# A change to a kernel

A Trainium2 kernel in Tile for eight cores. Each change is traced through the code before it is run; then its result is given, and at the end why.

## The inputs

From the reference program:

~~~python
kernel_name = 'mk_decoder_postln_d1_seqx_r8_92580d'
~~~

The reference program's inputs, by name, type and shape, before any split over the cores:

~~~text
x: bfloat16 [32, 56, 128]
ctx_1024: bfloat16 [32, 1500, 128]
L0_attn_w_qkv: bfloat16 [128, 384]
L0_attn_proj_matrix: bfloat16 [16, 8, 32]
L0_attn_w_out: bfloat16 [128, 128]
L0_attn_b_out: bfloat16 [128]
L0_xattn_Wq: bfloat16 [128, 128]
L0_xattn_bq: bfloat16 [128]
L0_xattn_Wk: bfloat16 [128, 128]
L0_xattn_bk: bfloat16 [128]
L0_xattn_Wv: bfloat16 [128, 128]
L0_xattn_bv: bfloat16 [128]
L0_xattn_Wo: bfloat16 [128, 128]
L0_xattn_bo: bfloat16 [128]
L0_ffn_W1: bfloat16 [128, 512]
L0_ffn_b1: bfloat16 [512]
L0_ffn_quantum_phases: bfloat16 [512]
L0_ffn_quantum_weights_real: bfloat16 [512]
L0_ffn_quantum_weights_imag: bfloat16 [512]
L0_ffn_W2: bfloat16 [512, 128]
L0_ffn_b2: bfloat16 [128]
~~~

## The kernel

This version passes the check below. Parts that the changes do not touch are left out, as marked.

~~~python
import contextlib
import numpy as np
import ml_dtypes
import concourse.bass as bass
from concourse import mybir
BF = mybir.dt.bfloat16
F32 = mybir.dt.float32
ACT = mybir.ActivationFunctionType
ALU = mybir.AluOpType
ENG = mybir.EngineType
NQ = 56
NB = 4
KC = 125
NC = 12
TP = 2
EPS = 1e-5
MAGIC = 12582912.0
TWO_PI = float(2.0 * np.pi)
SCALE = float(1.0 / np.sqrt(8.0))
def input_shard_spec():
    core = ("core_a", "core_b", "hbm")
    return {"x": (core, None, None), "ctx_1024": (core, None, None)}
def _constants():
# ... lines 24 to 26 left out
    pmask = (p // 8 == np.arange(16)[None]).astype(np.float32)
    hmask = (p % 64 // 8 == np.arange(8)[None]).astype(np.float32)
    eps = np.float32(1e-8)
    parts = []
# ... lines 31 to 35 left out
    zep[0:3] = np.array(parts)[:, None]
    return np.concatenate([ident, kvmask, pmask, zep, hmask], 1).astype(ml_dtypes.bfloat16)
def _selections():
    m = np.arange(64)
    sel = np.zeros((128, 4, 64))
    for s in range(2):
        mine = m[m // 8 % 2 == s]
        sel[32 * (mine // 16) + mine % 16, s, mine] = 1
        sel[32 * (mine // 16) + 16 + mine % 16, 2 + s, mine] = 1
    return sel.reshape(128, 256).astype(ml_dtypes.bfloat16)
def kernel(tc, ins, outs):
# ... lines 47 to 51 left out
    with contextlib.ExitStack() as es:
        one = es.enter_context(tc.tile_pool(name="one", bufs=1))
        wk = es.enter_context(tc.tile_pool(name="wk", bufs=3))
        pp = es.enter_context(tc.tile_pool(name="pp", bufs=5))
        ps_o = es.enter_context(tc.tile_pool(name="ps_o", bufs=1, space=bass.MemoryType.PSUM))
        ps_m = es.enter_context(tc.tile_pool(name="ps_m", bufs=3, space=bass.MemoryType.PSUM))
        head = es.enter_context(contextlib.ExitStack())
        ps_h = head.enter_context(tc.tile_pool(name="ps_h", bufs=4, space=bass.MemoryType.PSUM))
        es.enter_context(tc.manual_schedule(engines={ENG.PE, ENG.Activation, ENG.DVE, ENG.Pool, ENG.SP}))
        tiles = []
        def mtile(shape, dtype, tag, name):
            tiles.append(name)
            return ps_m.tile(shape, dtype, tag=tag, name=name)
        def mm(o, l, r, start=True, stop=True, **kw):
            return nc.tensor.matmul(o, l, r, start=start, stop=stop, skip_group_check=True, **kw)
        def mmc(o, l, r, start=True, stop=True):
            m = l.shape[-1]
            for j in range(0, m, 32):
                e = min(j + 32, m)
                mm(o[j:e], l[:, j:e], r, start, stop)
        def vcopy(o, i):
            return nc.vector.tensor_copy(out=o, in_=i)
        def acopy(o, i):
            return nc.scalar.copy(out=o, in_=i)
        def flat(t):
            return t.rearrange("p a b -> p (a b)")
        xt = one.tile([128, 2, 128], BF, name="xt")
        nc.vector.memset(xt[:], 0.0)
        xv = x.rearrange("(a b) n d -> b n a d", b=2)
        csa = one.tile([128, 216], BF, name="csa")
        ident, kvmask, pmask = csa[:, 0:128], csa[:, 128:160], csa[:, 160:176]
        zep, hmask = csa[:, 176:208], csa[:, 208:216]
        wqkv = one.tile([128, 384], BF, name="wqkv")
        proj = one.tile([128, 32], BF, name="proj")
        wraw = one.tile([128, 4, 128], BF, name="wraw")
        wout = one.tile([128, 128], BF, name="wout")
        w1 = one.tile([128, 512], BF, name="w1")
        w2 = one.tile([128, 4, 128], BF, name="w2")
        rows = one.tile([32, 128], BF, name="rows")
        brow = one.tile([128, 3, 128], BF, name="brow")
        b1row = one.tile([128, 512], BF, name="b1row")
        nc.vector.memset(rows[:], 0.0)
        nc.vector.memset(brow[:], 0.0)
        KEY = [0, 0, 0, 4]
        cT = [one.tile([128, 1504], BF, name=f"cT{b}") for b in range(NB)]
        kT = [one.tile([128, 1500], BF, name=f"kT{b}") for b in range(NB)]
        wT = one.tile([128, 4, 128], BF, name="wT")
        wvT, wqT, woT, wkT = (wT[:, i, :] for i in range(4))
        vv = [one.tile([128, NC, 8, 32], BF, name=f"vv{b}") for b in range(NB)]
        va = [one.tile([128, 4, 64], BF, name=f"va{b}") for b in range(NB)]
        def rows_of(b):
            return slice(64 * (b % 2), 64 * (b % 2) + NQ)
        crows = ctx.rearrange("b k d -> (b k) d")
        def load_ctx(b, lo, hi):
            r = 1500 * b - KEY[b]
            nc.sync.dma_start_transpose(out=cT[b][:, lo:hi], in_=crows[r + lo:r + hi])
        def load_w(e, i, n):
            e.dma_start(out=wraw[:, i, :], in_=ins["L0_xattn_" + n][:, :])
        nc.scalar.preload_act_table_set("natural_log_exp_and_others")
        nc.sync.dma_start(out=csa[:], in_=ca[:, :])
        nc.sync.dma_start(out=xt[0:NQ], in_=xv[0])
        nc.gpsimd.dma_start(out=xt[64:64 + NQ], in_=xv[1])
        nc.gpsimd.dma_start(out=proj[:], in_=ins["L0_attn_proj_matrix"].rearrange("h d f -> (h d) f"))
        nc.sync.dma_start(out=wqkv[:], in_=ins["L0_attn_w_qkv"][:, :])
        load_w(nc.gpsimd, 3, "Wk")
        load_w(nc.gpsimd, 0, "Wv")
        load_w(nc.gpsimd, 1, "Wq")
        nc.gpsimd.dma_start(out=brow[0:1, 0, :], in_=ins["L0_attn_b_out"][None, :])
        nc.gpsimd.dma_start(out=rows[0:1, :], in_=ins["L0_xattn_bq"][None, :])
        load_ctx(0, 0, 752)
        load_ctx(0, 752, 1504)
        nc.sync.dma_start(out=wout[:], in_=ins["L0_attn_w_out"][:, :])
        nc.sync.dma_start(out=rows[1:2, :], in_=ins["L0_xattn_bv"][None, :])
        for i, n in enumerate(("quantum_phases", "quantum_weights_real", "quantum_weights_imag")):
            nc.sync.dma_start(out=rows[4 + 4 * i:8 + 4 * i, :], in_=ins["L0_ffn_" + n].rearrange("(c p) -> c p", p=128))
        load_ctx(1, 0, 1504)
        load_w(nc.sync, 2, "Wo")
        load_ctx(2, 0, 1504)
        load_ctx(3, 0, 1504)
        nc.sync.dma_start(out=brow[0:1, 1, :], in_=ins["L0_xattn_bo"][None, :])
        nc.sync.dma_start(out=brow[0:1, 2, :], in_=ins["L0_ffn_b2"][None, :])
        for b in range(4):
            nc.gpsimd.memset(vv[b][:, :, :, 16:32], 1.0)
        for b in (2, 3):
            nc.gpsimd.memset(va[b][:], 0.0)
            nc.gpsimd.memset(va[b][rows_of(b), :, 32:64], 1.0)
        nc.gpsimd.memset(b1row[:], 0.0)
        mhalf = one.tile([128, 1], F32, name="mhalf")
        nc.vector.memset(mhalf[:], -0.5)
        magic = one.tile([128, 1], F32, name="magic")
        nc.vector.memset(magic[:], MAGIC)
        epsc = one.tile([128, 1], F32, name="epsc")
        nc.vector.memset(epsc[:], EPS)
        ones = one.tile([128, 128], BF, name="ones")
        nc.vector.memset(ones[:], 1.0)
        for b in range(2):
            nc.vector.memset(va[b][:], 0.0)
            nc.vector.memset(va[b][rows_of(b), :, 32:64], 1.0)
        x1b = one.tile([128, 2, 128], BF, name="x1b")
        x2b = one.tile([128, 2, 128], BF, name="x2b")
        x2T = one.tile([128, 2, 128], BF, name="x2T")
        frac = one.tile([128, 2, 4, 128], F32, name="frac")
        ob = one.tile([128, 2, 128], BF, name="ob")
        mine = one.tile([128, 128], BF, name="mine")
        mine2 = one.tile([NQ, 128], BF, name="mine2")
        last = one.tile([NQ, 128], BF, name="last")
        got, got1, got2 = (one.tile([NQ // TP, 8, TP * 128], BF, name=f"got{b}") for b in range(3))
        hello = one.tile([NQ // TP, 8, TP * 2], BF, name="hello")
        gotl = one.tile([NQ // TP, 8, TP * 128], BF, name="gotl")
        nc.vector.memset(x1b[:], 0.0)
        pbd = one.tile([128, 16, 32], BF, name="pbd")
        vecs = one.tile([128, 32], F32, name="vecs")
        hmf, bqm = (one.tile([128, 8], F32, name=n) for n in ("hmf", "bqm"))
        qbd = [one.tile([128, 8, NQ], BF, name=f"qbd{b}") for b in range(NB)]
        ste = [one.tile([128, 9], F32, name=f"ste{i}") for i in range(4)]
        def rstd_eps(mv, sl):
            rs = wk.tile([128, 1], F32, tag="rs", name="rse")
            nc.gpsimd.tensor_tensor(out=rs[sl], in0=mv[sl, 1:2], in1=mhalf[sl], op=ALU.pow)
            return rs
        def rstd_of(mv, sl, on_act, name):
            rs = wk.tile([128, 1], F32, tag="rs", name="rs" + name)
            if on_act:
                nc.scalar.activation(out=rs[sl], in_=mv[sl, 1:2], func=ACT.Ln, bias=epsc[sl])
                nc.scalar.activation(out=rs[sl], in_=rs[sl], func=ACT.Exp, scale=-0.5)
            else:
                nc.gpsimd.tensor_scalar(out=rs[sl], in0=mv[sl, 1:2], scalar1=EPS, scalar2=None, op0=ALU.add)
                nc.gpsimd.tensor_tensor(out=rs[sl], in0=rs[sl], in1=mhalf[sl], op=ALU.pow)
            return rs
        def stats(r, sl, name):
            st = wk.tile([128, 6], F32, tag="st", name="st" + name)
            mv = wk.tile([128, 2], F32, tag="mv", name="mv" + name)
            nc.vector.bn_stats(out=st[sl], in_=r)
            nc.vector.bn_aggr(out=mv[sl], in_=st[sl])
            return mv
        def normed(o, py, sl, mv, rs):
            return nc.vector.tensor_scalar(out=o, in0=py, scalar1=mv[sl, 0:1], scalar2=rs[sl], op0=ALU.subtract, op1=ALU.mult)
        def transpose(o, i, col):
            k, m = i.shape[0], i.shape[-1]
            idn = ident[0:k, 0:k] if k == 128 or i.base_partition() == 0 else ident[64:64 + k, 64:64 + k]
            if not col:
                return nc.tensor.transpose(o, i, idn)
            for j in range(0, m, 32):
                e = min(j + 32, m)
                nc.tensor.transpose(o[j:e], i[:, j:e], idn)
        qf = [one.tile([128, 4, 128], BF, name=f"qf{a}") for a in range(2)]
        kfs = [None, None]
        def features(a, first):
            t_ = (lambda o, i: nc.tensor.transpose(o, i, ident)) if first else (lambda o, i: transpose(o, i, True))
            m_ = mm if first else mmc
            tile, tag = (ps_h.tile, "h") if first else (mtile, "m")
            px = tile([128, 128], BF, tag=tag, name="px")
            t_(px[:], xt[:, a, :])
            xT = wk.tile([128, 128], BF, tag="xT", name="xT")
            vcopy(xT[:], px[:])
            yield 70, 150, 0
            pq = tile([128, 2, 128], F32, tag=tag, name="pq")
            m_(pq[:, 0, :], wqkv[:, 128:256], xT[:])
            m_(pq[:, 1, :], wqkv[:, 0:128], xT[:])
            pv = tile([128, 128], F32, tag=tag, name="pv")
            m_(pv[:], xT[:], wqkv[:, 256:384])
            kqT = wk.tile([128, 2, 128], BF, tag="kqT", name="kqT")
            cp = acopy if first else vcopy
            cp(kqT[:], pq[:])
            for b in (2 * a, 2 * a + 1):
                s = rows_of(b)
                cp(va[b][s, :, 0:32], pv[s].rearrange("p (c j) -> p c j", c=4))
            yield 200, 750, 0
            ke = wk.tile([128, 512], BF, tag="ke", name="ke")
            kr = wk.tile([128, 512], BF, tag="kr", name="kr")
            qe = wk.tile([128, 4, 128], BF, tag="qe", name="qe")
            if first:
                pk = [ps_h.tile([128, 256], F32, tag="h", name="pk") for i in range(2)]
                for i in range(2):
                    mm(pk[i][:], kqT[:, 0, :], flat(pbd[:, 8 * i:8 * i + 8, :]))
            else:
                pk = tile([128, 512], F32, tag=tag, name="pk")
                m_(pk[:], kqT[:, 0, :], flat(pbd[:]))
                nc.scalar.activation(out=ke[:], in_=pk[:], func=ACT.Exp)
                yield 260, 0, 1500
                nc.vector.tensor_scalar(out=ke[:], in0=ke[:], scalar1=1.0, scalar2=None, op0=ALU.min)
                nc.vector.scalar_tensor_tensor(out=kr[:], in0=pk[:], scalar=1.0, in1=ke[:], op0=ALU.add, op1=ALU.max)
            pf = tile([128, 4, 128], F32, tag=tag, name="pf")
            for c in range(4):
                m_(pf[:, c, :], flat(pbd[:, 4 * c:4 * c + 4, :]), kqT[:, 1, :])
            if first:
                for i in range(2):
                    ci = slice(256 * i, 256 * i + 256)
                    nc.scalar.activation(out=ke[:, ci], in_=pk[i][:], func=ACT.Exp)
                    nc.vector.tensor_scalar(out=kr[:, ci], in0=pk[i][:], scalar1=0.0, scalar2=None, op0=ALU.max)
                nc.vector.tensor_scalar(out=ke[:], in0=ke[:], scalar1=1.0, scalar2=None, op0=ALU.min)
            ws = (slice(0, 64), slice(64, 128)) if first else (slice(0, 128),)
            for w in ws:
                nc.scalar.activation(out=qe[:, :, w], in_=pf[:, :, w], func=ACT.Exp)
            kfs[a] = (ke, kr) if first else (kr,)
            yield 270, 950, 600
            for w in ws:
                nc.vector.tensor_scalar(out=qe[:, :, w], in0=qe[:, :, w], scalar1=1.0, scalar2=None, op0=ALU.min)
                nc.vector.scalar_tensor_tensor(out=qf[a][:, :, w], in0=pf[:, :, w], scalar=1.0, in1=qe[:, :, w],
                                               op0=ALU.add, op1=ALU.max)
                yield 0, 950, 0
        def attend(b, first):
            a, h, sl = b // 2, 64 * (b % 2), rows_of(b)
            w = sl
            tile, tag = (ps_h.tile, "h") if first else (mtile, "m")
            m_ = mm if first else mmc
            pkv = tile([128, 8, 32], F32, tag=tag, name="pkv")
            for c in range(4):
                for i, f in enumerate(kfs[a]):
                    m_(flat(pkv[:, 2 * c:2 * c + 2, :]), f[:, 128 * c:128 * c + 128], va[b][:, c, :],
                       i == 0 and (not first or c == 0), i == len(kfs[a]) - 1)
            km = wk.tile([128, 8, 32], BF, tag="kvm", name="kvm")
            nc.vector.tensor_tensor(out=km[:], in0=pkv[:], in1=kvmask.unsqueeze(1).broadcast_to([128, 8, 32]),
                                    op=ALU.mult)
            yield 140, 340, 0
            pa = tile([128, 2, NQ], F32, tag=tag, name="pa")
            for c in range(4):
                mm(pa[32 * c:32 * c + 32, 1, :], zep, ones[:, 0:NQ], True, False)
            for t in (1, 0):
                for c in range(4):
                    mm(pa[32 * c:32 * c + 32, t, :], km[:, 2 * c + t, :], qf[a][:, c, w], False, True)
            zr = wk.tile([128, NQ], F32, tag="zr", name="zr")
            nc.vector.reciprocal(out=zr[:], in_=pa[:, 1, :])
            aT = wk.tile([128, NQ], BF, tag="aT", name="aT")
            nc.vector.tensor_tensor(out=aT[:], in0=pa[:, 0, :], in1=zr[:], op=ALU.mult)
            if first:
                py = tile([128, 128], F32, tag=tag, name="py")
                m_(py[sl], ones[:, 0:NQ], brow[:, 0, :], True, False)
                m_(py[sl], ident[:, sl], xt[:, a, :], False, False)
            yield 110, 680, 0
            if not first:
                py = tile([128, 128], F32, tag=tag, name="py")
                m_(py[sl], ones[:, 0:NQ], brow[:, 0, :], True, False)
                m_(py[sl], ident[:, sl], xt[:, a, :], False, False)
            m_(py[sl], aT[:], wout[:], False, True)
            mv = stats(py[sl], sl, "a")
            rs = rstd_of(mv, sl, first, "a")
            x1T = wk.tile([128, NQ], BF, tag="x1T", name="x1T")
            if first:
                yc = wk.tile([128, 128], BF, tag="yc", name="yca")
                dg = wk.tile([128, NQ], BF, tag="dg", name="dga")
                nc.vector.tensor_scalar(out=yc[sl], in0=py[sl], scalar1=mv[sl, 0:1], scalar2=None, op0=ALU.subtract)
                nc.vector.tensor_scalar(out=dg[sl], in0=ident[sl, sl], scalar1=rs[sl], scalar2=None, op0=ALU.mult)
                yield
                pt = tile([128, NQ], F32, tag=tag, name="pt")
                mm(pt[:], yc[sl], dg[sl])
                vcopy(x1T[:], pt[:])
                yield
                pq = [tile([128, NQ], F32, tag=tag, name=f"pq{i}") for i in range(2)]
                for i in (1, 0):
                    mm(pq[i][:], wqT, x1T[:])
                nc.vector.scalar_tensor_tensor(out=qbd[b][:, 0:5], in0=pq[0][:].unsqueeze(1).broadcast_to([128, 5, NQ]), scalar=vecs[:, 0:1],
                                               in1=hmask[:, 0:5].unsqueeze(2).broadcast_to([128, 5, NQ]), op0=ALU.add, op1=ALU.mult)
                for j in range(5, 8):
                    nc.scalar.activation(out=qbd[b][:, j], in_=pq[1][:], func=ACT.Identity, scale=hmf[:, j:j + 1], bias=bqm[:, j:j + 1])
                normed(x1b[sl, a, :], py[sl], sl, mv, rs)
                yield
                return
            yield 210, 400, 850
            normed(x1b[sl, a, :], py[sl], sl, mv, rs)
            yield 0, 320, 0
            pt = tile([128, 128], BF, tag=tag, name="pt")
            transpose(pt[:], x1b[:, a, :], True)
            vcopy(x1T[:], pt[:, sl])
            yield
            pq = tile([128, NQ], F32, tag=tag, name="pq")
            m_(pq[:], wqT, x1T[:])
            nc.vector.scalar_tensor_tensor(out=qbd[b][:], in0=pq[:].unsqueeze(1).broadcast_to([128, 8, NQ]), scalar=vecs[:, 0:1],
                                           in1=hmask.unsqueeze(2).broadcast_to([128, 8, NQ]), op0=ALU.add, op1=ALU.mult)
            yield
        def context(b, c):
            return cT[b][:, KEY[b] + KC * c:KEY[b] + KC * c + KC]
        def score(o, b, u, k, q, start=True, stop=True):
            h = slice(64 * u, 64 * u + 64)
            return mm(o, kT[b][h, k], flat(qbd[b][h, q]), start, stop)
        def keys(b, first):
            for g in range(3):
                p = (ps_h.tile if first else mtile)([128, 500], F32, tag="h" if first else "m", name="pk")
                (mm if first else mmc)(p[:], wkT, cT[b][:, KEY[b] + 500 * g:KEY[b] + 500 * g + 500])
                (acopy if first else vcopy)(kT[b][:, 500 * g:500 * g + 500], p[:])
                yield
        def values(b, first):
            for g in range(3):
                p = mtile([128, 4, 128], F32, tag="m", name="pvv")
                for c in range(4):
                    (mm if first else mmc)(p[:KC, c, :], context(b, 4 * g + c), wvT)
                (acopy if first else vcopy)(vv[b][:KC, 4 * g:4 * g + 4, :, 0:16],
                                            p[:KC].rearrange("k c (g d) -> k c g d", d=16))
                yield 270, 600, 0
        turnb = one.tile([128, 4, NQ], F32, name="turnb")
        recs = one.tile([128, 48 + NQ], F32, name="recs")
        nc.gpsimd.memset(recs[:], 1.0)
        cl = one.tile([128, 48 + NQ], F32, name="cl")
        good = one.tile([128, 48 + NQ], BF, name="good")
        def clip(w):
            nc.vector.tensor_scalar(out=cl[:, w], in0=recs[:, w], scalar1=1e25, scalar2=1e-25, op0=ALU.min, op1=ALU.max)
        def compare(w):
            nc.vector.tensor_tensor(out=good[:, w], in0=cl[:, w], in1=recs[:, w], op=ALU.is_equal)
        def after(b, po):
            a, h, sl = b // 2, 64 * (b % 2), rows_of(b)
            oc = wk.tile([128, 4, NQ], BF, tag="oc", name="oc")
            vcopy(flat(oc[:]), po)
            yield 0, 350, 0
            pot = mtile([128, 4, 4, 32], BF, tag="m", name="pot")
            for i in range(4):
                transpose(pot[sl, 2 * (i % 2) + i // 2].rearrange("p a b -> p (a b)"), oc[:, i, :], True)
# ... lines 357 to 359 left out
            for s in range(2):
                nc.vector.tensor_tensor(out=o5[:, :, :, s, :], in0=pot[sl, 2 * s:2 * s + 2, :, 8 * s:8 * s + 8],
                                        in1=rec[sl, 2 * s:2 * s + 2].unsqueeze(3).broadcast_to([NQ, 2, 4, 8]), op=ALU.mult)
            yield 270, 700, 0
            pt = mtile([128, 128], BF, tag="m", name="pto")
            transpose(pt[:], ob[:, a, :], True)
            oT = wk.tile([128, NQ], BF, tag="oT", name="oT")
            nc.vector.tensor_scalar(out=oT[:], in0=pt[:, sl], scalar1=vecs[:, 1:2], scalar2=None, op0=ALU.add)
            yield 70, 200, 0
            py = mtile([128, 128], F32, tag="m", name="pyx")
            m_ = mmc
            m_(py[sl], ones[:, 0:NQ], brow[:, 1, :], True, False)
            m_(py[sl], ident[:, sl], x1b[:, a, :], False, False)
            m_(py[sl], oT[:], woT, False, True)
# ... lines 374 to 377 left out
            yield 0, 320, 0
            pt = mtile([128, 128], BF, tag="m", name="ptx")
            transpose(pt[:], x2b[:, a, :], True)
            vcopy(x2T[:, a, sl], pt[:, sl])
            yield 70, 100, 0
            ph = mtile([128, 4, NQ], F32, tag="m", name="ph")
            for c in range(4):
                cs = slice(128 * c, 128 * c + 128)
                m_(ph[:, c, :], w1[:, cs], x2T[:, a, sl], True, True)
            t = wk.tile([128, 4, NQ], F32, tag="t", name="t")
            n = wk.tile([128, 4, NQ], F32, tag="n", name="n")
            e = nc.gpsimd
            nc.vector.scalar_tensor_tensor(out=t[:], in0=ph[:], scalar=0.1 / TWO_PI, in1=turnb[:], op0=ALU.mult, op1=ALU.add)
            e.tensor_scalar(out=n[:], in0=t[:], scalar1=MAGIC, scalar2=MAGIC, op0=ALU.add, op1=ALU.subtract)
            e.tensor_tensor(out=frac[:, a, :, sl], in0=t[:], in1=n[:], op=ALU.subtract)
            if b == 2:
# ... lines 394 to 396 left out
        def after_last(b, po):
            a, sl = b // 2, rows_of(b)
            oc = [wk.tile([128, 2, NQ], BF, tag=f"oc{r}", name=f"oc{r}") for r in range(2)]
            pv = po.rearrange("p (r s n) -> p r s n", r=2, s=2)
            vcopy(oc[0][:], pv[:, 0])
            vcopy(oc[1][:], pv[:, 1])
            py = ps_t.tile([128, 128], F32, tag="t", name="pyx")
            mm(py[sl], ones[:, 0:NQ], brow[:, 1, :], True, False)
            mm(py[sl], bvb[:], woT, False, False)
            mm(py[sl], ident[:, sl], x1b[:, a, :], False, False)
            yield
            pn = mtile([128, 2, NQ], F32, tag="m", name="pn")
            for r in range(2):
                for t in (1, 0):
# ... lines 411 to 415 left out
            oT = wk.tile([128, NQ], BF, tag="oT", name="oT")
            nc.vector.tensor_tensor(out=oT[:], in0=pn[:, 0, :], in1=rec, op=ALU.mult)
            yield
            mm(py[sl], oT[:], woT, False, True)
            nc.vector.bn_stats(out=ste[3][sl, 0:6], in_=py[sl])
            yield
            mv = wk.tile([128, 2], F32, tag="mv", name="mvx")
# ... lines 423 to 425 left out
            ph = [mtile([128, 2, NQ], F32, tag="m", name="ph0"), ps_o.tile([128, 512], F32, tag="o", name="ph1")[:, 0:2 * NQ].rearrange("p (c n) -> p c n", c=2)]
            for k in range(2):
                for i in range(2):
                    mm(ph[k][:], ident, turns[:, i, 2 * k:2 * k + 2].unsqueeze(2).broadcast_to([128, 2, NQ]), i == 0, False)
            yield
            yc = wk.tile([128, 128], BF, tag="yc", name="yc")
            dg = wk.tile([128, NQ], BF, tag="dg", name="dg")
            nc.vector.tensor_scalar(out=yc[sl], in0=py[sl], scalar1=mv[sl, 0:1], scalar2=None, op0=ALU.subtract)
            nc.vector.tensor_scalar(out=dg[sl], in0=ident[sl, sl], scalar1=rs[sl], scalar2=None, op0=ALU.mult)
            yield
            pt = mtile([128, NQ], F32, tag="m", name="ptx")
            mm(pt[:], yc[sl], dg[sl])
            vcopy(x2T[:, a, sl], pt[:])
            yield
            for c in range(4):
                mm(ph[c // 2][:, c % 2, :], w1s[:, 128 * c:128 * c + 128], x2T[:, a, sl], False, True)
            yield
            n = [wk.tile([128, 2, NQ], F32, tag=f"n{k}", name=f"n{k}") for k in range(2)]
            nc.vector.tensor_scalar(out=n[0][:], in0=ph[0][:], scalar1=MAGIC, scalar2=None, op0=ALU.add)
            nc.scalar.activation(out=n[1][:], in_=ph[1][:], func=ACT.Identity, bias=magic[:])
            nc.scalar.activation(out=x2b[sl, a, :], in_=yc[sl], func=ACT.Copy, scale=rs[sl])
            yield
            for k in range(2):
# ... lines 449 to 451 left out
        fl = one.tile([1, 1], mybir.dt.int32, name="fl")
        def count():
            clip(slice(48, 48 + NQ))
            yield
            compare(slice(48, 48 + NQ))
            yield
            pc = mtile([128, 48 + NQ], F32, tag="m", name="pc")
            mm(pc[0:1, :], ones[:, 0:1], good[:])
            yield
            nc.vector.tensor_reduce(out=fl[:], in_=pc[0:1, :], axis=mybir.AxisListType.X, op=ALU.min)
            yield
        pbm = one.tile([128, 896], BF, name="pbm")
        ocm = one.tile([128, 4, NQ], BF, name="ocm")
        mx = one.tile([112, 8, 3], F32, name="mx")
        mxs = one.tile([112, 8], F32, name="mxs")
        mxb = one.tile([112, 16], BF, name="mxb")
        hsel = one.tile([16, 8], BF, name="hsel")
        recm = one.tile([128, 4, 4], F32, name="recm")
        neg = one.tile([16, KC], BF, name="neg")
        bd = one.tile([16, 8, 112], BF, name="bd")
        oTm = one.tile([128, NQ], BF, name="oTm")
        stm = one.tile([128, 6], F32, name="stm")
        mvm = one.tile([128, 2], F32, name="mvm")
        rsm = one.tile([128, 1], F32, name="rsm")
        tm, nm = (one.tile([128, 4, NQ], F32, name=n) for n in ("tm", "nm"))
        def with_max():
            p0, p1, p2 = ps = [ps_t.tile([128, 512], F32, tag="t", name="pmx") for _ in range(3)]
            v, s, p, order = nc.vector, nc.scalar, nc.tensor, tc.alloc_semaphore("order")
            X = mybir.AxisListType.X
            used = [p0, p1, p2, pbm, ocm, mx, mxs, mxb, hsel, neg, bd, oTm, stm, mvm, rsm, tm, nm, csa, wT, w1, vecs, recm, ones,
                    brow, turnb, epsc, x1b, x2b, x2T, ob, frac] + qbd + kT + vv
            stages = []
            def on(e, *work):
                stages.append((e, work))
            def rowmax(b, h):
                hs = slice(64 * (h // 4), 64 * (h // 4) + 64)
                on(p, *[lambda g=g: mm(ps[g][:112, 0:500], flat(qbd[b][hs, 2 * (h % 4):2 * (h % 4) + 2]),
                                       kT[b][hs, 500 * g:500 * g + 500]) for g in range(3)])
                on(v, *[lambda g=g: v.tensor_reduce(out=mx[:, h, g:g + 1], in_=ps[g][:112, 0:500], axis=X, op=ALU.max)
                        for g in range(3)])
            def chunk_scores(b, c):
                for u in range(2):
                    score(ps[u][:KC, 0:448], b, u, slice(KC * c, KC * c + KC), slice(0, 8), True, False)
                    i = mm(ps[u][:KC, 0:448], neg[:], flat(bd[:, 4 * u:4 * u + 4]), False, True)
                return i
            def chunk(b, c):
                on(p, lambda: chunk_scores(b, c))
                on(s, *[lambda u=u: s.activation(out=pbm[:KC, 448 * u:448 * u + 448], in_=ps[u][:KC, 0:448], func=ACT.Exp, scale=SCALE)
                        for u in range(2)])
                on(p, lambda: products_av(b, c, p2, pbm))
            def row(b):
# ... lines 503 to 505 left out
                on(v, lambda: v.tensor_reduce(out=mxs[:], in_=mx[:], axis=X, op=ALU.max))
                on(v, lambda: vcopy(mxb[:, 0:8], mxs[:]))
                on(v, lambda: v.tensor_tensor(out=mxs[:], in0=mxs[:], in1=mxb[:, 0:8], op=ALU.subtract))
                on(v, lambda: vcopy(mxb[:, 8:16], mxs[:]))
                on(p, lambda: mm(p0[0:16, 0:112], mxb[:], ident[0:112, 0:112]))
                on(v, lambda: v.tensor_tensor(out=bd[:], in0=p0[0:16, 0:112].unsqueeze(1).broadcast_to([16, 8, 112]),
                                              in1=hsel.unsqueeze(2).broadcast_to([16, 8, 112]), op=ALU.mult))
                for c in range(NC):
                    chunk(b, c)
                on(v, lambda: vcopy(flat(ocm[:]), p2[:, 0:224]))
                pot = p0[:].rearrange("p (k j d) -> p k j d", k=4, j=4)
                at = [128 * (2 * (i % 2) + i // 2) for i in range(4)]
# ... lines 518 to 520 left out
                on(v, *[lambda i=i: v.tensor_tensor(out=o5[:, :, :, i, :], in0=pot[sl, 2 * i:2 * i + 2, :, 8 * i:8 * i + 8],
                                                    in1=recm[sl, 2 * i:2 * i + 2].unsqueeze(3).broadcast_to([NQ, 2, 4, 8]),
                                                    op=ALU.mult) for i in range(2)])
                on(p, lambda: mm(p1[:, 0:NQ], ob[sl, a, :], ident[sl, sl]))
                on(v, lambda: v.tensor_scalar(out=oTm[:], in0=p1[:, 0:NQ], scalar1=vecs[:, 1:2], scalar2=None, op0=ALU.add))
                on(p, lambda: mm(p0[sl, 0:128], ones[:, 0:NQ], brow[:, 1, :], True, False),
                   lambda: mm(p0[sl, 0:128], ident[:, sl], x1b[:, a, :], False, False),
                   lambda: mm(p0[sl, 0:128], oTm[:], woT, False, True))
                on(v, lambda: v.bn_stats(out=stm[sl], in_=p0[sl, 0:128]))
                on(v, lambda: v.bn_aggr(out=mvm[sl], in_=stm[sl]))
                on(s, lambda: s.activation(out=rsm[sl], in_=mvm[sl, 1:2], func=ACT.Ln, bias=epsc[sl]))
                on(s, lambda: s.activation(out=rsm[sl], in_=rsm[sl], func=ACT.Exp, scale=-0.5))
                on(v, lambda: normed(x2b[sl, a, :], p0[sl, 0:128], sl, mvm, rsm))
                on(p, lambda: mm(p1[:, 0:NQ], x2b[sl, a, :], ident[sl, sl]))
                on(v, lambda: vcopy(x2T[:, a, sl], p1[:, 0:NQ]))
                ph = p0[:, 0:4 * NQ].rearrange("p (c n) -> p c n", c=4)
                for c in range(4):
                    cs = slice(128 * c, 128 * c + 128)
                    on(p, lambda c=c, cs=cs: mm(ph[:, c, :], w1[:, cs], x2T[:, a, sl], True, True))
                on(v, lambda: v.scalar_tensor_tensor(out=tm[:], in0=ph, scalar=0.1 / TWO_PI, in1=turnb[:], op0=ALU.mult, op1=ALU.add))
                on(v, lambda: v.tensor_scalar(out=nm[:], in0=tm[:], scalar1=MAGIC, scalar2=MAGIC, op0=ALU.add, op1=ALU.subtract))
                on(v, lambda: v.tensor_tensor(out=frac[:, a, :, sl], in0=tm[:], in1=nm[:], op=ALU.subtract))
            on(v, lambda: v.memset(neg[:], -1.0))
            on(v, lambda: v.tensor_tensor(out=hsel[:], in0=ident[0:16, 0:8], in1=ident[0:16, 8:16], op=ALU.add))
            for b in range(NB):
                row(b)
            with tc.tile_critical(name="with_max", done={(order, len(stages)): used}):
                for k, (e, work) in enumerate(stages):
                    if k:
                        e.wait_ge(order, k)
# ... lines 551 to 553 left out
        turn = one.tile([128, 4], F32, name="turn")
        tmp = one.tile([128, 4], F32, name="tmp")
        sc = one.tile([128, 2, 4], F32, name="sc")
        wrs, wis = (one.tile([128, 4], F32, name=n) for n in ("wrs", "wis"))
        turns = one.tile([128, 2, 4], BF, name="turns")
        b1c = one.tile([128, 4], F32, name="b1c")
        sel = one.tile([128, 4, 64], BF, name="sel")
        w1s = one.tile([128, 512], BF, name="w1s")
        bvb = one.tile([128, NQ], BF, name="bvb")
        def phases():
            p = nc.gpsimd
            p.tensor_scalar(out=turn[:], in0=vecs[:, 4:8], scalar1=1.0 / TWO_PI, scalar2=None, op0=ALU.mult)
            p.tensor_scalar(out=tmp[:], in0=turn[:], scalar1=MAGIC, scalar2=MAGIC, op0=ALU.add, op1=ALU.subtract)
            p.tensor_tensor(out=sc[:, 0, :], in0=turn[:], in1=tmp[:], op=ALU.subtract)
            p.tensor_scalar(out=sc[:, 1, :], in0=sc[:, 0, :], scalar1=0.25, scalar2=None, op0=ALU.add)
            p.tensor_scalar(out=tmp[:], in0=sc[:, 1, :], scalar1=MAGIC, scalar2=MAGIC, op0=ALU.add, op1=ALU.subtract)
            p.tensor_tensor(out=sc[:, 1, :], in0=sc[:, 1, :], in1=tmp[:], op=ALU.subtract)
            p.tensor_scalar(out=tmp[:], in0=vecs[:, 12:16], scalar1=0.1, scalar2=None, op0=ALU.mult)
            p.tensor_tensor(out=wrs[:], in0=vecs[:, 8:12], in1=tmp[:], op=ALU.mult)
            p.tensor_tensor(out=wis[:], in0=vecs[:, 12:16], in1=tmp[:], op=ALU.mult)
        def biased():
            pb1 = mtile([128, 4], F32, tag="m", name="pb1")
            mmc(pb1[0:32, 0:1], w2[:, 3, 0:32], ones[:, 0:1])
            for c in range(4):
                mmc(pb1[:, c:c + 1], b1row[:, 128 * c:128 * c + 128], ones[:, 0:1])
            vcopy(b1c[:], pb1[:])
            nc.vector.tensor_scalar(out=w1s[:], in0=w1[:], scalar1=0.1 / TWO_PI, scalar2=None, op0=ALU.mult)
            vcopy(bvb[:], vecs[:, 1:2].broadcast_to([128, NQ]))
            p = nc.gpsimd
            p.tensor_scalar(out=b1c[:], in0=b1c[:], scalar1=0.1 / TWO_PI, scalar2=None, op0=ALU.mult)
            p.tensor_tensor(out=turn[:], in0=sc[:, 0, :], in1=b1c[:], op=ALU.add)
            p.tensor_copy(out=turnb[:], in_=turn[:].unsqueeze(2).broadcast_to([128, 4, NQ]))
            p.tensor_copy(out=turns[:, 0, :], in_=turn[:])
            p.tensor_tensor(out=turn[:], in0=turn[:], in1=turns[:, 0, :], op=ALU.subtract)
            p.tensor_copy(out=turns[:, 1, :], in_=turn[:])
            yield
        def load_vecs():
            pv = mtile([128, 32], BF, tag="m", name="pvec")
            nc.tensor.transpose(pv[:], rows[:], ident[0:32, 0:32])
            vcopy(vecs[:], pv[:])
            vcopy(hmf[:], hmask)
            nc.vector.tensor_scalar(out=bqm[:], in0=hmask, scalar1=vecs[:, 0:1], scalar2=None, op0=ALU.mult)
        junk = ps_o.tile([128, 512], F32, tag="o", name="junk")
        def warm(n):
            for _ in range(n):
                mm(junk[:, 0:64], ones[:], ones[:, 0:64])
        f0, s0, s1 = features(0, True), attend(0, True), attend(1, False)
        v0, k0 = values(0, True), keys(0, True)
        warm(40)
        next(f0)
        for i in range(2):
            hs = slice(8 * i, 8 * i + 8)
            nc.vector.tensor_tensor(
                out=pbd[:, hs], in0=proj[:].unsqueeze(1).broadcast_to([128, 8, 32]),
                in1=pmask[:, hs].unsqueeze(2).broadcast_to([128, 8, 32]), op=ALU.mult)
        warm(9)
        next(f0)
        warm(9)
        next(f0)
        for i, j in ((3, 4), (0, 2)):
            pw = mtile([128, 2, 128], BF, tag="m", name="pw")
            for k in range(i, j):
                nc.tensor.transpose(pw[:, k - i, :], wraw[:, k, :], ident)
            acopy(wT[:, i:j], pw[:, 0:j - i])
        next(f0)
        next(s0)
        next(k0)
        next(k0)
        next(s0)
        next(f0)
        next(k0)
        next(v0)
        load_vecs()
        next(s0)
        next(v0)
        next(v0)
        warm(12)
        next(s0)
        warm(8)
        next(s0)
        pw = mtile([128, 128], BF, tag="m", name="pwo")
        nc.tensor.transpose(pw[:], wraw[:, 2, :], ident)
        vcopy(woT, pw[:])
        phases()
        head.close()
        main = es.enter_context(contextlib.ExitStack())
        ps_s = main.enter_context(tc.tile_pool(name="ps_s", bufs=2, space=bass.MemoryType.PSUM, reuse_waits="tile"))
        AV_, S_, E_ = 223, 310, 800
        FEATURES = [(70, 150, 0, 1), (200, 750, 0, 2), (260, 0, 0, 1, 478), (270, 800, 0, 1, 478), (0, 820, 0, 0)]
        ATTEND = [(140, 340, 0, 1), (110, 680, 0, 1), (210, 400, 900, 1), (0, 320, 0, 0), (70, 100, 0, 1), (30, 560, 0, 1)]
        KEYS = [(260, 585, 0, 1)] * 3
        VALUES = [(270, 600, 0, 1)] * 3
        AFTER = [(0, 350, 0, 0), (270, 700, 0, 1), (70, 200, 0, 1), (210, 400, 900, 1), (0, 320, 0, 0), (70, 100, 0, 1),
                 (130, 320, 0, 1)]
        side = []
        clock = {"pe": 0, "dve": 0, "act": 0, "start": 0}
        free = [0, 0, 0]
        FAR = 10 ** 9
        def add(g, costs, dls, ready=0):
            side.append({"g": g, "c": list(costs), "d": list(dls), "t": ready, "held": []})
        def begin(e):
            t = max(clock["pe"], e["t"])
            n = e["c"][0][3]
            return max(t, sorted(free)[n - 1]) if n else t
# ... lines 658 to 683 left out
        def step():
            clock["start"] = max(clock["act"], clock["pe"] + 190)
            clock["act"] = clock["start"] + E_
            clock["pe"] += AV_
            while True:
                end = max(clock["act"], clock["start"] + E_) - 190 - S_ + 40
                able = [e for e in side if begin(e) + e["c"][0][0] <= end]
                if not able:
                    break
                part(min(able, key=lambda e: e["d"][0]))
        def scores(prev):
            clock["pe"] = max(clock["pe"], prev + 60) + S_
        def finish(i):
            while True:
                due = [e for e in side if e["d"][0] <= i]
                if not due:
                    break
                part(min(due, key=lambda e: begin(e)))
        def by(last, n, gap=1.0):
            return [last - gap * (n - 1 - i) for i in range(n)]
        def both(f, *more):
            yield from f
            for m in more:
                add(*m, clock["dve"])
        def clears():
            for t in (ob, x2b):
# ... lines 710 to 720 left out
            yield
        nc.sync.dma_start(out=b1row[0:1, :], in_=ins["L0_ffn_b1"][None, :])
        nc.sync.dma_start(out=w1[:], in_=ins["L0_ffn_W1"][:, :])
        nc.sync.dma_start(out=w2[:], in_=ins["L0_ffn_W2"].rearrange("(c p) d -> p c d", p=128))
        nc.gpsimd.dma_start(out=flat(sel[:]), in_=cb[:, :])
        add(s1, ATTEND, by(11, 6))
        add(keys(1, False), KEYS, (10, 14, 18))
        add(biased(), [(20, 500, 0, 1)], (21,), 12000)
        add(values(1, False), VALUES, (13, 17, 21))
        add(clears(), [(0, 300, 0, 0)] * 3, (11, 12, 20))
        add(both(features(1, False), (attend(2, False), ATTEND, by(22, 6, 1.3)), (attend(3, False), ATTEND, by(34, 6, 1.5))),
            FEATURES, by(12, 5))
        for b in (2, 3):
            add(values(b, False), VALUES, [12 * b + k for k in (1, 5, 9)])
            add(keys(b, False), KEYS, [12 * b + k for k in (-2, 2, 6)])
        pend = []
        cur = [None]
        def products_av(b, c, po, pt_):
            for r in range(2):
                for j in range(4):
                    g = 4 * r + j
                    i = mm(po[32 * j:32 * j + 32, 112 * r:112 * r + 112], vv[b][:KC, c, g, :], pt_[:KC, 112 * g:112 * g + 112],
                       c == 0 and r == 0, c == NC - 1)
            return i
        def flush():
            b, c, pt_ = pend.pop(0)
            if c == 0:
                cur[0] = ps_o.tile([128, 512], F32, tag="o", name=f"po{b}")
            po = cur[0][:, 0:224]
            products_av(b, c, po, pt_)
            if b == NB - 1 and c > 2:
                mm(cur[0][0:32, 384:512], ones[:, 0:32], ones[:], False, True)
            if c == NC - 1 and b < NB - 1:
                g = after(b, po)
                add(g, AFTER, by(12 * b + 26, 7, 1.5), clock["pe"] + 190)
        for b in range(NB):
            for c in range(NC):
                finish(12 * b + c)
                s = ps_s.tile([128, 2, 512], F32, tag="s", name="s")
                pb = pp.tile([128, 896], BF, tag="p", name="p")
# ... lines 761 to 763 left out
                nc.scalar.activation(out=pb[:KC].rearrange("p (u k) -> p u k", u=2), in_=s[:KC, :, 0:448],
                                     func=ACT.Exp, scale=SCALE)
                pend.append((b, c, pb))
                if len(pend) > 2:
# ... lines 768 to 774 left out
        ps_t = es.enter_context(tc.tile_pool(name="ps_t", bufs=4, space=bass.MemoryType.PSUM, reuse_waits="tile"))
        sn = one.tile([128, 2, 4], F32, name="sn")
        av = one.tile([128, 4], F32, name="av")
        dA = one.tile([128, 4, 128], BF, name="dA")
        sb = one.tile([128, 2, 4, 128], BF, name="sb")
        def sines(a, w, c=slice(0, 4), scale=TWO_PI):
            nc.scalar.activation(out=sb[:, a, c, w], in_=frac[:, a, c, w], func=ACT.Sin, scale=scale)
        def ffn(a, w, o, st, tile, tag, parts):
            n = w.stop - w.start
            sl = slice(0, n)
            k = 4 // parts
            pz = [ps_t.tile([128, k, n], F32, tag="t", name="pz") for _ in range(parts)]
            for c in range(4):
                cs = slice(128 * c, 128 * c + 128)
                mm(pz[c // k][:, c % k, :], b1row[:, cs], ones[:, 0:n], c % k == 0, False)
                mm(pz[c // k][:, c % k, :], w1[:, cs], x2T[:, a, w], False, False)
            yield
            ab = wk.tile([128, 4, 128], BF, tag="ab", name="ab")
# ... lines 793 to 805 left out
            mv = wk.tile([128, 2], F32, tag="mv", name="mve")
# ... lines 807 to 813 left out
        def broadcast(k, o, i):
            return cc.remote_dma_broadcast_einops(o, i, remote_sem=cc.sems[k], repeat="R (q t) f -> S q R (t f)", sizes={"t": TP})
        ov = out.rearrange("(r a b) (q t) d -> b a q r (t d)", a=2, b=2, t=TP)
        pace = one.tile([1, 1], F32, name="pace")
        def store(e, b, i):
            e.dma_start(out=ov[b % 2, b // 2], in_=i)
# ... lines 820 to 824 left out
        def forwards(tile, tag):
            return (ffn(0, w0, mine[:], ste[0], tile, tag, 2), ffn(1, w2_, mine2[:], ste[1], ps_t.tile, "t", 1),
                    ffn(1, w3, last[:], ste[2], tile, tag, 2))
        def amplitude(c):
            if c == 3:
                return nc.vector.tensor_scalar(out=dA[:, c, :], in0=ident, scalar1=av[:, c:c + 1], scalar2=None, op0=ALU.mult)
            return nc.scalar.activation(out=dA[:, c, :], in_=ident, func=ACT.Copy, scale=av[:, c:c + 1])
        g3, (f0, f2, f3), cn = after_last(3, cur[0][:, 0:224]), forwards(mtile, "m"), count()
# ... lines 833 to 907 left out
~~~

## The check

Each version is built for the chip and then run in the instruction-level simulator with its race detector on. The run must end, and the outputs must be finite and agree with the reference within bounds. A version can fail by a data race, a semaphore race, a deadlock, NaN or inf, wrong values, a read of memory that it has not written, or a refusal by the build. The simulator fills memory that was never written with NaN and refuses most reads of bytes that still belong to an earlier tile. Tile gives a tile its slot at its first write; tiles of one tag take their slots in the order in which the code first writes them, while other ready work may be reordered; a deadlock over slots is found when the kernel is built. The race detector takes semaphore waits and drains, with what follows from them, as order. Queue order serves between TensorE's matmuls and transposes, except in the row-tile case below; on another engine it does not order a compute instruction's write after an earlier compute instruction's read, whatever the distance. It also counts as data races, when nothing orders them, two engines on one PSUM bank and 32-partition quadrant, reads included; two matmuls from different row tiles of one tiling mode into one bank and quadrant; and two Pool instructions in which different Q7 cores both read or both write the same 16 partitions, the cores being counted from each operand's start partition. A wait on an engine's compute instruction covers its earlier compute instructions. Most reads of SBUF or PSUM bytes last written under another tensor's name are refused, padding included.

## Change 1, to the kernel above

~~~diff
--- before.py
+++ after.py
@@ -110,7 +110,7 @@
         nc.scalar.preload_act_table_set("natural_log_exp_and_others")
         nc.sync.dma_start(out=csa[:], in_=ca[:, :])
         nc.sync.dma_start(out=xt[0:NQ], in_=xv[0])
-        nc.gpsimd.dma_start(out=xt[64:64 + NQ], in_=xv[1])
+        nc.sync.dma_start(out=xt[64:64 + NQ], in_=xv[1])
         nc.gpsimd.dma_start(out=proj[:], in_=ins["L0_attn_proj_matrix"].rearrange("h d f -> (h d) f"))
         nc.sync.dma_start(out=wqkv[:], in_=ins["L0_attn_w_qkv"][:, :])
         load_w(nc.gpsimd, 3, "Wk")
@@ -161,7 +161,7 @@
         nc.vector.memset(x1b[:], 0.0)
         pbd = one.tile([128, 16, 32], BF, name="pbd")
         vecs = one.tile([128, 32], F32, name="vecs")
-        hmf, bqm = (one.tile([128, 8], F32, name=n) for n in ("hmf", "bqm"))
+        hmf = one.tile([128, 8], F32, name="hmf")
         qbd = [one.tile([128, 8, NQ], BF, name=f"qbd{b}") for b in range(NB)]
         ste = [one.tile([128, 9], F32, name=f"ste{i}") for i in range(4)]
         def rstd_eps(mv, sl):
@@ -290,19 +290,22 @@
                 yc = wk.tile([128, 128], BF, tag="yc", name="yca")
                 dg = wk.tile([128, NQ], BF, tag="dg", name="dga")
                 nc.vector.tensor_scalar(out=yc[sl], in0=py[sl], scalar1=mv[sl, 0:1], scalar2=None, op0=ALU.subtract)
+                yield
                 nc.vector.tensor_scalar(out=dg[sl], in0=ident[sl, sl], scalar1=rs[sl], scalar2=None, op0=ALU.mult)
-                yield
-                pt = tile([128, NQ], F32, tag=tag, name="pt")
+                pq = [tile([128, NQ], F32, tag=tag, name=f"pq{i}") for i in range(2)]
+                for i in (1, 0):
+                    mm(pq[i][:], rows[0:1, :], ones[0:1, 0:NQ], True, False)
+                pt = mtile([128, NQ], F32, tag="m", name="pt")
                 mm(pt[:], yc[sl], dg[sl])
                 vcopy(x1T[:], pt[:])
                 yield
-                pq = [tile([128, NQ], F32, tag=tag, name=f"pq{i}") for i in range(2)]
                 for i in (1, 0):
-                    mm(pq[i][:], wqT, x1T[:])
-                nc.vector.scalar_tensor_tensor(out=qbd[b][:, 0:5], in0=pq[0][:].unsqueeze(1).broadcast_to([128, 5, NQ]), scalar=vecs[:, 0:1],
-                                               in1=hmask[:, 0:5].unsqueeze(2).broadcast_to([128, 5, NQ]), op0=ALU.add, op1=ALU.mult)
-                for j in range(5, 8):
-                    nc.scalar.activation(out=qbd[b][:, j], in_=pq[1][:], func=ACT.Identity, scale=hmf[:, j:j + 1], bias=bqm[:, j:j + 1])
+                    mm(pq[i][:], wqT, x1T[:], False, True)
+                nc.vector.tensor_tensor(out=qbd[b][:, 0:6], in0=pq[0][:].unsqueeze(1).broadcast_to([128, 6, NQ]),
+                                        in1=hmask[:, 0:6].unsqueeze(2).broadcast_to([128, 6, NQ]), op=ALU.mult)
+                for j in (6, 7):
+                    nc.scalar.activation(out=qbd[b][:, j], in_=pq[1][:], func=ACT.Copy, scale=hmf[:, j:j + 1])
+                yield
                 normed(x1b[sl, a, :], py[sl], sl, mv, rs)
                 yield
                 return
@@ -591,8 +594,6 @@
             pv = mtile([128, 32], BF, tag="m", name="pvec")
             nc.tensor.transpose(pv[:], rows[:], ident[0:32, 0:32])
             vcopy(vecs[:], pv[:])
-            vcopy(hmf[:], hmask)
-            nc.vector.tensor_scalar(out=bqm[:], in0=hmask, scalar1=vecs[:, 0:1], scalar2=None, op0=ALU.mult)
         junk = ps_o.tile([128, 512], F32, tag="o", name="junk")
         def warm(n):
             for _ in range(n):
@@ -606,6 +607,7 @@
             nc.vector.tensor_tensor(
                 out=pbd[:, hs], in0=proj[:].unsqueeze(1).broadcast_to([128, 8, 32]),
                 in1=pmask[:, hs].unsqueeze(2).broadcast_to([128, 8, 32]), op=ALU.mult)
+        vcopy(hmf[:], hmask)
         warm(9)
         next(f0)
         warm(9)
@@ -620,19 +622,20 @@
         next(k0)
         next(k0)
         next(s0)
-        next(f0)
+        next(v0)
+        next(s0)
         next(k0)
-        next(v0)
-        load_vecs()
-        next(s0)
         next(v0)
         next(v0)
         warm(12)
         next(s0)
         warm(8)
         next(s0)
+        next(f0)
         pw = mtile([128, 128], BF, tag="m", name="pwo")
         nc.tensor.transpose(pw[:], wraw[:, 2, :], ident)
+        load_vecs()
+        next(s0)
         vcopy(woT, pw[:])
         phases()
         head.close()
~~~

### Trace

1. The diff, hunk by hunk:
   - `xt[64:64 + NQ]` is loaded on `nc.sync`, not `nc.gpsimd`.
   - `bqm` is gone; `hmf` stays, F32 [128, 8].
   - `attend`, `first` branch: a new `yield` before `dg`. `pq` (two tag "h" tiles) is now written earlier by a one-row bias matmul. `pt` moves to `mtile` (tag "m"). The `wqT` matmuls take `False, True`. `qbd` heads 0:6 come from DVE `tensor_tensor` and 6, 7 from ACT `Copy`. A `yield` precedes `normed`.
   - `load_vecs` loses the `hmf` and `bqm` lines.
   - `vcopy(hmf[:], hmask)` follows the `pbd` loop.
   - The driver order of `f0`, `s0`, `k0`, `v0`, `load_vecs` changes.

2. The `xt` load. `nc.vector.memset(xt[:], 0.0)` still precedes it, and both halves are plain DMAs to disjoint partitions 0:56 and 64:120. Tile orders the DMA after the memset, and the `px` transpose after both. The Trainium skill (DMA page) says SP issues plain copies through HWDGE, so the operand is legal.

3. Does each generator have enough yields?
   - `s0` new: after `km`, after `py` start, after `yc`, after `x1T`, after `qbd`, after `normed`: 6. Calls: one before the two `next(k0)`, one after, one after `next(v0)`, one after `warm(12)`, one after `warm(8)`, one after `load_vecs()`: 6.
   - `f0`: yields 70, 200, 270 and two in the last `ws` loop: 5; the calls are 5, the last after the sixth-from-end block's `next(s0)`.
   - `k0` and `v0`: 3 and 3.
   
   No StopIteration arises, and every piece is emitted.

4. Could the four "h" slots run out? Tag "h" in first-write order: `px`, `pq`, `pv`, `pk`, `pk`, `pf`, `pkv`, key 0, key 1, `pa`, `py`, key 2, `pq1`, `pq0`. `pf` is now read last in the fifth `next(f0)`, after the fifth `next(s0)`. `py` is read last by `normed` in the sixth.
   - At `pa` and `py`: `pf` is held; `pkv` ends with `km`, keys 0 and 1 with their `acopy`. All those readers come earlier in code.
   - At key 2: held are `pf` and `py`; `pa` ended with `aT`.
   - At `pq1`, `pq0`: held are `pf` and `py`; key 2 ends with an earlier ACT copy, and the fourth slot is free once `pa` has been read. That makes exactly 4 with both `pq` live.
   
   Until the fifth `next(s0)` no further "h" tile is asked for, because `pt` went to tag "m". With `pt` in "h" the total would have been 5; with it in "m" it is 4.

5. Does a fixed rotation of slots break step 4? Under rotation `pf`, sixth, sits in slot 1 and `pa`, tenth, would want slot 1. In the old order the last `pf` read followed `pa`'s read on DVE, a cycle that the passing build would have met. Slots thus come from whatever is free, as Tile's free-pool allocation says.

6. Tag "m", three slots: `pw`, `pw`, `pvv`, `pvv`, `pvv`, `pt`, `pwo`, `pvec`. The second `pvv` waits for the first `pw`'s `acopy`, the third for the second's, `pt` for the first `pvv`'s. All are earlier ACT copies. At the end `pwo` is held until `vcopy(woT, pw[:])` while `pvec` is written and read by `vcopy(vecs[:], pv[:])`: two of three slots. `tiles` gains one name before the main loop; lines 658 to 683, which may use it, are left out, so nothing is concluded from that.

7. Is there a cross-engine cycle? In the fourth `next(s0)`: DVE `dg` needs ACT's `rs` (third call); PE bias matmuls need slots freed by ACT key 2 and DVE `aT`; PE `pt` needs `yc`, `dg`; DVE `x1T` needs `pt`. In the fifth: PE `wqT` needs `x1T`; DVE and ACT read `pq`. Then DVE finishes `qf` from `pf` and `qe`, whose Exp ran in the third `next(f0)`. Every arrow points backwards in code order.

8. The bias matmul: `mm(pq[i][:], rows[0:1, :], ones[0:1, 0:NQ], True, False)`. Stationary [1, 128], moving [1, 56], output [128, 56]: `bq[m] * 1`. `rows[0:1]` is memset, then loaded with `bq` by DMA; `ones` is memset. Both start at partition 0, both BF. Output is 224 bytes in one bank. By the Trainium skill's PSUM page, the starting matmul clears the bank's bits over the four quadrants written and sets them on its columns, so the later `False, True` matmul adds. No other matmul enters those two banks between.

9. The one-row matmul occupies a small row tile while `wqT` uses all 128 rows, into the same bank. Does anything beyond queue order separate them? PE order is bias 1, bias 0, `pt`, then `wqT`. `vcopy(x1T[:], pt[:])` waits on the `pt` matmul, and a wait on an engine's compute instruction covers its earlier compute instructions; `wqT` waits on `x1T`. Both bias writes are therefore ordered by semaphores. The two biases have separate banks, and `pt`, K = 56, a third.

10. Values: old heads were `(pq + vecs[:, 0:1]) * hmask`; `vecs` column 0 was the transposed BF `bq`, so the same number is now added in fp32 PSUM. Heads 0:6 on DVE: in0 [128, 6, 56] from PSUM, in1 SBUF broadcast, only one PSUM input. Heads 6 and 7: ACT `Copy` with `scale=hmf[:, j:j + 1]`, giving `pq * hmask`. All eight heads are written. DVE reads `pq0`, ACT `pq1`: different banks.

11. Moved reads. `hmf` is written by DVE from `csa` before ACT reads it. `vecs` is now written late; between, the `first` branch no longer reads it, and `phases()`, `s1` and `biased` all follow `load_vecs()`. The remaining `qf[0][:, :, 64:128]` is needed by `attend(1, False)`, run later; `attend(0)` reads `w` = 0:56, within the half finished by the fourth `next(f0)`. `x1b` rows 0:56 come in the sixth `next(s0)`, before `s1` transposes `x1b`. No printed line still names `bqm`.

12. Weighing: no fault remains. The riskiest new access is the four-way occupancy of tag "h" with `pf` held late, closed by `pt = mtile([128, NQ], F32, tag="m", name="pt")`; next is the mixed-row accumulation, closed by the `x1T` wait. A pass is forecast, with the left-out scheduling lines the remaining uncertainty.

Verdict before the run: it passes the check (chance of passing: 87 in 100).

### Result

The version passed the check.

## Why change 1 passed

A near version deadlocked:

~~~text
concourse.bass_interp.DeadlockException: Deadlock detected!
Tile pt_437 (needed by I-438, InstMatmult from kernel.py::66) is waiting for a slot of tag 'h' of pool 'ps_h' (bufs=4); all of that tag's slots are held by pf_329, pq0_433, pq1_434, py_384.
If the tiles on a line above must be live at the same time, raise bufs= for their tag or give some of them another tag.
Core 0, ins I-439, InstTensorCopy from kernel.py::73 deadlocked waiting for instruction I-438, InstMatmult from kernel.py::66 to complete in instruction I-439
Core 0, ins I-440, InstMatmult from kernel.py::66 deadlocked waiting for instruction I-438, InstMatmult from kernel.py::66 to start in instruction I-440
[cut]
~~~

From that version to this one:

~~~diff
--- before.py
+++ after.py
@@ -245,7 +245,5 @@
             kfs[a] = (ke, kr) if first else (kr,)
             yield 270, 950, 600
-            for k, w in enumerate(ws):
-                if k:
-                    vcopy(hmf[:], hmask)
+            for w in ws:
                 nc.vector.tensor_scalar(out=qe[:, :, w], in0=qe[:, :, w], scalar1=1.0, scalar2=None, op0=ALU.min)
                 nc.vector.scalar_tensor_tensor(out=qf[a][:, :, w], in0=pf[:, :, w], scalar=1.0, in1=qe[:, :, w],
@@ -298,5 +296,5 @@
                 for i in (1, 0):
                     mm(pq[i][:], rows[0:1, :], ones[0:1, 0:NQ], True, False)
-                pt = tile([128, NQ], F32, tag=tag, name="pt")
+                pt = mtile([128, NQ], F32, tag="m", name="pt")
                 mm(pt[:], yc[sl], dg[sl])
                 vcopy(x1T[:], pt[:])
@@ -610,4 +608,5 @@
                 out=pbd[:, hs], in0=proj[:].unsqueeze(1).broadcast_to([128, 8, 32]),
                 in1=pmask[:, hs].unsqueeze(2).broadcast_to([128, 8, 32]), op=ALU.mult)
+        vcopy(hmf[:], hmask)
         warm(9)
         next(f0)
~~~

The tightest point is tag `"h"` in `attend(0, True)`, whose pool has `bufs=4`. When the two `pq` tiles receive their bias matmuls, `pf` still has a reader to come: the last read of its second half is in the last `next(f0)`, which comes after the fifth `next(s0)`. `py` is kept for `normed` in the sixth. With `pq0` and `pq1`, all four slots are taken. The `pq` tiles cannot be released until `mm(pq[i][:], wqT, x1T[:], False, True)` and its readers have run, and those need `x1T`, the copy of `pt`.

`pt = mtile([128, NQ], F32, tag="m", name="pt")` keeps that chain moving in the fourth `next(s0)`, because `ps_m` has three slots and the earlier `pvv` tile is freed by an ACT copy.

In the near version `pt` used `tile(..., tag=tag)`, tag `"h"`. The message lists the holders as `pf_329`, `pq0_433`, `pq1_434` and `py_384`, with `pt_437` waiting; the copy I-439 and the matmul I-440 wait on I-438. That is the fifth tile in four slots. The slot rule comes from the check's statement of Tile and the message. The other two differences move `vcopy(hmf[:], hmask)` from the last `next(f0)`, after the fifth `next(s0)` reads `hmf`, to a place ahead of that read; that is a separate repair, and no run ties it to this deadlock.

On a chip. No chip run of this version is shown, and a pass in the simulator leaves that open.

The trace in hindsight. The forecast was right. Step 4 decided it: four holders with `pt` in tag "m", five with it in "h", exactly the four holders and the waiting tile that the near version's message prints. One false spot: step 3 puts the last `f0` call "after the sixth-from-end block's `next(s0)`"; it follows the fifth of six `next(s0)` calls, as step 4 says. The other counts hold on recounting: 6 and 6 for `s0`, 5 for `f0`, 3 each for `k0` and `v0`, eight tag "m" tiles up to `pvec`. Step 5 inferred free-pool slots; the message's set of four holders agrees. Step 6 left the use of `tiles` in the omitted scheduling lines open; the pass settles that for the simulator alone.

To carry over. When a change writes accumulating PSUM tiles earlier, count every tile of that tag still awaiting a later reader, including one whose reader was moved later, and check that the tile feeding the accumulation's end can still get a slot.
